# A change to a kernel

A Trainium2 kernel in Tile. Each change is traced through the code before it is run; then its result is given, and at the end why.

## The inputs

From the reference program:

~~~python
kernel_name = 'mk_adj_preln_d2_adj_128_641b36'
def setup_inputs(seed: int = 0):
    np.random.seed(seed)
    _w = jnp.asarray
    def _rec_inputs():
        import jax
        import jax.numpy as jnp
        _gk = jax.random.key(seed)
        x = -0.003407 + 1.001 * jax.random.normal(jax.random.fold_in(_gk, 1), (3327, 128), jnp.float32)
        _a = jax.random.bernoulli(jax.random.fold_in(_gk, 2), 0.00961827, (3327, 3327))
        _a = jnp.logical_or(_a, jnp.swapaxes(_a, -1, -2))
        _a = jnp.logical_or(_a, jnp.eye(3327, dtype=bool))
        _af = _a.astype(jnp.float32)
        _af = _af * jax.random.uniform(jax.random.fold_in(_gk, 3), (3327, 3327), jnp.float32, 0.05, 1)
        adj = _af
        return x, adj
    x, adj = _rec_inputs()
    def _L0_gnn_setup():
        import jax, jax.numpy as jnp
        import numpy as np
        N = 1024
        IN_DIM = 128
        OUT_DIM = 128
        HEADS = 4
        def _gatv2_head(x, A_shape, w1, w2, a, Wlin):
            x1 = x @ w1
            x2 = x @ w2
            E = jax.nn.leaky_relu(x1[:, None, :] + x2[None, :, :], negative_slope=0.01)
            s = E @ a
            s = jnp.tanh(s / 8.0) * 8.0
            s = jnp.exp(s) * A_shape
            s = s / jnp.sum(s, axis=-1, keepdims=True)
            out = s @ x @ Wlin.T
            return jax.nn.leaky_relu(out, negative_slope=0.01)
        key = jax.random.key(seed)
        ks = jax.random.split(key, 7)
        x = jax.random.normal(ks[0], (N, IN_DIM), dtype=jnp.float32)
        A_shape = jax.random.uniform(ks[1], (N, N), dtype=jnp.float32)
        w1 = jax.random.normal(ks[2], (HEADS, IN_DIM, OUT_DIM), dtype=jnp.float32)
        w2 = jax.random.normal(ks[3], (HEADS, IN_DIM, OUT_DIM), dtype=jnp.float32)
        a = jax.random.normal(ks[4], (HEADS, OUT_DIM), dtype=jnp.float32)
        Wlin = jax.random.normal(ks[5], (HEADS, OUT_DIM, IN_DIM), dtype=jnp.float32) * (1.0 / np.sqrt(IN_DIM))
        w = jax.random.normal(ks[6], (OUT_DIM * HEADS, OUT_DIM), dtype=jnp.float32)
        return {'x': x, 'A_shape': A_shape, 'w1': w1, 'w2': w2, 'a': a, 'Wlin': Wlin, 'w': w}
    _L0_gnn_all = _L0_gnn_setup()
    _L0_gnn_in = {k: v for k, v in _L0_gnn_all.items() if k in ('w1', 'w2', 'a', 'Wlin', 'w', )}
    del _L0_gnn_all
    def _L1_gnn_setup():
        import jax, jax.numpy as jnp
        import numpy as np
        N = 8192
        IN_DIM = 128
        OUT_DIM = 128
        EDGE_P = 0.002
        key = jax.random.key(seed)
        k1, k2, k3, k4 = jax.random.split(key, 4)
        H = jax.random.normal(k1, (N, IN_DIM), dtype=jnp.float32)
        A = (jax.random.uniform(k2, (N, N)) < EDGE_P).astype(jnp.float32)
        limit = np.sqrt(6.0 / (IN_DIM + OUT_DIM)).astype(np.float32)
        W = jax.random.uniform(k3, (OUT_DIM, IN_DIM), minval=-limit, maxval=limit, dtype=jnp.float32)
        bound = 1.0 / np.sqrt(IN_DIM)
        b = jax.random.uniform(k4, (OUT_DIM,), minval=-bound, maxval=bound, dtype=jnp.float32)
        return {'H': H, 'A': A, 'W': W, 'b': b}
    _L1_gnn_all = _L1_gnn_setup()
    _L1_gnn_in = {k: v for k, v in _L1_gnn_all.items() if k in ('W', 'b', )}
    del _L1_gnn_all
    return {
        "x": x,
        "adj": adj,
        "L0_gnn_w1": _L0_gnn_in["w1"],
        "L0_gnn_w2": _L0_gnn_in["w2"],
        "L0_gnn_a": _L0_gnn_in["a"],
        "L0_gnn_Wlin": _L0_gnn_in["Wlin"],
        "L0_gnn_w": _L0_gnn_in["w"],
        "L1_gnn_W": _L1_gnn_in["W"],
        "L1_gnn_b": _L1_gnn_in["b"],
    }
~~~

## The kernel

This version passes the check below. Parts that the changes do not touch are left out, as marked.

~~~python
from contextlib import ExitStack
import concourse.bass as bass
import concourse.tile as tile
from concourse import mybir
from concourse.bass import ds
from concourse.masks import make_identity
from concourse._compat import with_exitstack
F32 = mybir.dt.float32
AF = mybir.ActivationFunctionType
OP = mybir.AluOpType
AX = mybir.AxisListType
PSUM = bass.MemoryType.PSUM
P = 128
SLOPE = 0.01
CAP = 8.0
EPS = 1e-5
BANK = 512
# ... lines 18 to 28 left out
def _norm_relu(nc, pool, out, x):
# ... lines 30 to 36 left out
    sq = pool.tile(big, F32, name="ln_sq")
# ... lines 38 to 41 left out
    nc.vector.tensor_scalar(var, sqs, 1.0 / d, EPS, op0=OP.mult, op1=OP.add)
    rstd = pool.tile([P, nb], F32, name="ln_rstd")
    _inv_sqrt(nc, pool, rstd, var)
    nc.vector.scalar_tensor_tensor(out, out, 0.0, rstd[:, :, None].to_broadcast(big), op0=OP.max, op1=OP.mult)
SLOTS = 32
# ... lines 47 to 54 stand in the diff
    H = w1.shape[0]
    NB = NP // P
    BIG = [P, NB, D]
    parts, at = [], 0
    while at < NP:
# ... lines 60 to 66 left out
    with ExitStack() as l0:
        res = l0.enter_context(tc.tile_pool(name="d_res", bufs=1))
        h_sb = res.tile(BIG, F32, name="d_h")
        hT = res.tile([P, NP], F32, name="d_hT")
# ... lines 71 to 76 left out
        sel = res.tile([P, H, 63], F32, name="d_sel")
        nc.scalar.dma_start(w1_sb, w1.rearrange("h k d -> k h d"))
        nc.scalar.dma_start(w_sb, w.rearrange("(h k) d -> k h d", k=P))
        with tc.tile_pool(name="d_pre", bufs=1) as pre, tc.tile_pool(
            name="d_pre_ps", bufs=4, space=PSUM
        ) as pre_ps:
            w2_sb = pre.tile([P, H, D], F32, name="d_w2")
# ... lines 84 to 99 left out
            for b0 in range(0, NB, 4):
# ... lines 101 to 105 left out
                for h in range(H):
                    px = pre_ps.tile([P, BANK], F32, name="d_pre_x")
# ... lines 108 to 114 left out
        ps_tr = l0.enter_context(tc.tile_pool(name="d_ps_tr", bufs=1, space=PSUM))
        ps_acc = l0.enter_context(tc.tile_pool(name="d_ps_acc", bufs=1, space=PSUM))
        x_flat = x_sb.rearrange("p b d -> p (b d)")
        with tc.For_i(0, NB, 1) as ib:
# ... lines 119 to 133 left out
            for h in range(H):
                s = spool.tile([P, NP], F32, name="d_s")
                for c0, width in parts:
# ... lines 137 to 140 left out
                    for m in range(32):
                        rs = []
# ... lines 143 to 180 left out
                po = ps_tr.tile([P, 4, P], F32, name="d_tr")
# ... lines 182 to 193 left out
def _sparse_layers(tc, nc, x, adj, w1, w2, a, wlin, w, gw, gb_sb, gwT, x_sb, dinv, flag, ident, out):
    NP, D = x.shape
    H = w1.shape[0]
    NB = NP // P
    BIG = [P, NB, D]
# ... lines 199 to 209 stand in the diff
        AT_d = dram.tile([NS * NP, 4 * P], F32, name="AT_d")
        w1_sb = res.tile([P, H, D], F32, name="w1_sb")
        w2_sb = res.tile([P, H, D], F32, name="w2_sb")
        wlinT = res.tile([P, H, D], F32, name="wlinT")
        w_sb = res.tile([P, H, D], F32, name="w_sb")
# ... lines 215 to 221 stand in the diff
        qmask = res.tile([P, 8], F32, name="qmask")
        hoff = res.tile([P, 2], F32, name="hoff")
        ones = res.tile([P, P], F32, name="ones")
        lower = res.tile([P, P], F32, name="lower")
        rowid = res.tile([P, 1], F32, name="rowid")
# ... lines 227 to 241 left out
        nc.gpsimd.affine_select(qmask, qmask, [[16, 8]], OP.is_ge, 0.0, base=15, channel_multiplier=-1)
        nc.gpsimd.affine_select(lower, ones, [[1, P]], OP.is_gt, 0.0, base=0, channel_multiplier=-1)
        nc.gpsimd.affine_select(lower[:, HALF:], lower[:, HALF:], [[0, HALF]], OP.is_ge, 0.0, base=-HALF, channel_multiplier=1)
        pa = l0.enter_context(tc.tile_pool(name="pa", bufs=1))
        pb = l0.enter_context(tc.tile_pool(name="pb", bufs=2))
        pat = l0.enter_context(tc.tile_pool(name="pat", bufs=2))
# ... lines 248 to 260 stand in the diff
            nc.vector.tensor_scalar(yi, vi, 1, None, op0=OP.arith_shift_right)
            nc.vector.tensor_scalar(yi, yi, -1.0, float(0x5F3759DF), op0=OP.mult, op1=OP.add)
            yield
            q = pb.tile([P, n], F32, name="q")
# ... lines 265 to 269 left out
        def load(b):
            blks[b].adjb = pa.tile([P, NP], F32, name="adjb")
            nc.sync.dma_start(blks[b].adjb, adj[b * P:(b + 1) * P, :])
        def prep(b, k):
            adjb = blks[b].adjb
            hTb = pb.tile([P, P], F32, name="hTb")
            nc.sync.dma_start(hTb, hT_d[:, b * P:(b + 1) * P])
            csum = pb.tile([P, 4], F32, name="csum")
# ... lines 278 to 286 stand in the diff
                for q in range(n):
# ... lines 288 to 297 stand in the diff
            codes = None
            part = NP // 4
            for sgm in range(64):
                if sgm % 32 == 0:
                    codes = pa.tile([P, 2, part], mybir.dt.uint16, name="codes")
                    for i in range(2):
                        c0 = (sgm // 16 + i) * part
# ... lines 305 to 313 left out
                    tab_at += 4
            while tab_at < NB:
# ... lines 316 to 321 stand in the diff
            nc.vector.tensor_scalar(dv[:, :1], deg, 1.0, None, op0=OP.add)
            nc.vector.tensor_scalar(dv[:, 1:2], dv[:, :1], 0.0, None, op0=OP.is_gt)
            nc.vector.tensor_scalar(dv[:, 2:], dv[:, 1:2], -1.0, 1.0, op0=OP.mult, op1=OP.add)
            nc.vector.scalar_tensor_tensor(dv[:, :1], dv[:, :1], 0.0, dv[:, 2:], op0=OP.max, op1=OP.add)
# ... lines 326 to 335 left out
            lq = pb.tile([P, 4, 8, 16], F32, name="lq", bufs=1)
            nc.vector.tensor_tensor(lq, modsel.rearrange("p (q s) -> p q s", q=8)[:, None].to_broadcast([P, 4, 8, 16]),
# ... lines 338 to 350 stand in the diff
            for r in range(EXTRA // 8):
                top = lists[:, 64 + 8 * r:64 + 8 * r + 8]
# ... lines 353 to 358 left out
            some = pb.tile([P, EXTRA], F32, name="some")
            cnt = pb.tile([P, 1], F32, name="cnt")
            nc.vector.tensor_scalar(some, ext[:, :EXTRA], 0.0, None, op0=OP.is_gt, op1=OP.add, accum_out=cnt)
            nc.vector.tensor_copy(ext[:, 41:42], rowid)
            nc.vector.tensor_copy(ext[:, 42:42 + H], p_all[:, b, H:])
# ... lines 364 to 370 stand in the diff
            nc.vector.tensor_add(end, cnt, ext[:, 40:41])
            yield
            lsum = pb.tile([P, 1], F32, name="lsum")
            nc.vector.tensor_reduce(lsum, lists[:, :64 + EXTRA], AX.X, OP.add)
            miss = pb.tile([P, 1], F32, name="miss")
# ... lines 376 to 381 left out
            oi = pb.tile([P, 2 * OVT * P], F32, name="oi")
            nc.vector.tensor_scalar(oi, iota_e, ext[:, 40:41], None, op0=OP.is_ge)
            yield
            nc.vector.scalar_tensor_tensor(oi, iota_e, end, oi, op0=OP.is_lt, op1=OP.mult)
# ... lines 386 to 392 stand in the diff
            ex = pb.tile([P, 2 * OVT, 48], F32, name="ex")
            nc.scalar.copy(ex, ex_ps)
            yield
            rel = pb.tile([P, 2 * OVT], F32, name="rel")
            nc.vector.tensor_sub(rel, epos, ex[:, :, 40])
            big = [P, 2 * OVT, EXTRA]
            hit = pb.tile(big, F32, name="lq", bufs=1)
            nc.vector.tensor_tensor(hit, rel[:, :, None].to_broadcast(big), iota_e[:, None, :EXTRA].to_broadcast(big), OP.is_equal)
            yield
            nc.vector.tensor_mul(hit, hit, ex[:, :, :EXTRA])
# ... lines 403 to 420 stand in the diff
            nc.scalar.activation(x1n, pm[:, :H * P].rearrange("p (h i) -> p h i", h=H), AF.Copy, scale=-1.0)
            pmx = pb.tile([P, 16, H], F32, name="pmx")
            nc.vector.tensor_tensor(pmx, tmask[:, :, None].to_broadcast([P, 16, H]),
# ... lines 424 to 532 stand in the diff
            nc.vector.tensor_tensor(agn, ag[:, :, :D], rec[:, :, None].to_broadcast([P, 2, D]), OP.mult)
            yield
            yield
            pt = ps_tr.tile([P, 4, P], F32, name="tr")
# ... lines 537 to 545 left out
            po = ps_tr.tile([P, 4, P], F32, name="tr")
# ... lines 547 to 555 left out
            py = ps_tr.tile([P, 4, P], F32, name="tr")
            for h in range(H):
                nc.tensor.matmul(py[:, 0, :], outT[:, h, :], w_sb[:, h, :], start=(h == 0), stop=(h == H - 1))
            xn = pv.tile([P, D], F32, name="xn")
            st = pb.tile([P, 3], F32, name="st")
            nc.vector.scalar_tensor_tensor(xn, x_sb[:, b, :], 1.0, py[:, 0, :], op0=OP.mult, op1=OP.add, accum_out=st[:, :1])
# ... lines 562 to 570 stand in the diff
            nc.vector.tensor_copy(st[:, 2:], k.dv[:, :1])
            yield
            rs = pb.tile([P, 2], F32, name="rs")
            yield from inv_root(rs, st[:, 1:])
            nc.vector.tensor_scalar(cen, cen, 0.0, rs[:, :1], op0=OP.max, op1=OP.mult)
# ... lines 576 to 579 left out
            pt = ps_tr.tile([P, 4, P], F32, name="tr")
# ... lines 581 to 584 left out
            ph1 = ps_tr.tile([P, 4, P], F32, name="tr")
            nc.tensor.matmul(ph1[:, 0, :], sq, gwT, start=True, stop=True)
            nc.vector.tensor_add(cen, ph1[:, 0, :], gb_sb)
            nc.vector.tensor_scalar(x_sb[:, b, :], cen, dinv[:, b:b + 1], None, op0=OP.mult)
            yield
# ... lines 590 to 604 stand in the diff
                    if next(preps[b], "end") == "end":
                        done[b] = NPREP
                    else:
# ... lines 608 to 633 stand in the diff
                hi = min(n, lo + 4)
                eng = nc.scalar if k % 2 else nc.sync
                eng.dma_start(v[:, lo:hi, :w], AT_d[s * NP + (j0 + lo) * P:s * NP + (j0 + hi) * P, :w].rearrange("(j p) i -> p j i", p=P))
# ... lines 637 to 645 stand in the diff
            yield
# ... lines 647 to 653 stand in the diff
            nc.scalar.dma_start(out[rows, :].rearrange("(b p) d -> p b d", p=P), xo)
        def layer1():
# ... lines 656 to 669 stand in the diff
                ending.append(strip_out(s, po))
            for e in ending:
# ... lines 672 to 677 stand in the diff
            nc.gpsimd.affine_select(rq3, ones[:, :1].to_broadcast([P, 8, 16]), [[-1, 8], [-8, 16]], OP.is_equal, 0.0,
                                    base=0, channel_multiplier=1)
            rq = pre.tile([P, 8], F32, name="rq")
            nc.vector.tensor_reduce(rq, rq3, AX.X, OP.add)
            nc.vector.tensor_copy(modsel.rearrange("p (q s) -> p q s", q=8), rq[:, :, None].to_broadcast([P, 8, 16]))
            wlin_sb = pre.tile([P, H, D], F32, name="wlin_sb")
            nc.scalar.dma_start(wlin_sb, wlin.rearrange("h o d -> o h d"))
            a_sb = pre.tile([H, D], F32, name="a_sb")
            nc.scalar.dma_start(a_sb, a)
            gw_sb = pre.tile([P, D], F32, name="gw_sb")
            nc.scalar.dma_start(gw_sb, gw)
# ... lines 689 to 699 stand in the diff
            nc.vector.tensor_copy(aT, pt[:, 1, :H])
            nc.vector.memset(sel, 0.0)
            nc.vector.tensor_scalar(sel[:, :, 31], aT, 1.0 - SLOPE, None, op0=OP.mult)
            wa = pre.tile([P, 3 * H], F32, name="wa")
            prod = pre.tile([P, H, D], F32, name="prod")
            nc.vector.tensor_mul(prod, w2_sb, a_bc)
            nc.vector.tensor_reduce(wa[:, :H], prod, AX.X, OP.add)
            nc.vector.tensor_mul(prod, w1_sb, a_bc)
# ... lines 708 to 715 stand in the diff
            nc.vector.tensor_scalar(tot, tot, 1.0 / D, None, op0=OP.mult)
            nc.vector.tensor_sub(cen, x_sb, tot[:, :, None].to_broadcast(BIG))
            sq = pre.tile(BIG, F32, name="sq")
            nc.scalar.activation(sq, cen, AF.Square)
            var = pre.tile([P, NB], F32, name="var")
            nc.vector.tensor_reduce(var, sq, AX.X, OP.add)
# ... lines 722 to 756 stand in the diff
            n = len(groups)
            for i in range(-1, n + 1):
                if i + 1 < n:
                    b, hb, m = groups[i + 1]
                    ht[i + 1] = stage_t(blks[b], hb, m)
                    slot()
                if 0 <= i < n:
                    b, hb, m = groups[i]
                    rs[i] = stage_z(blks[b], hb, m, ht.pop(i), slot)
# ... lines 766 to 777 stand in the diff
            for _ in lay:
                fetch()
def _dense_layer1(tc, nc, adj, gb_sb, gwT, x_sb, dinv, ident, out):
    NP = adj.shape[0]
    NB = NP // P
    D = gwT.shape[1]
    BIG = [P, NB, D]
    with ExitStack() as l1:
        res = l1.enter_context(tc.tile_pool(name="res1", bufs=1))
# ... lines 787 to 789 left out
        ps_o = l1.enter_context(tc.tile_pool(name="ps_o", bufs=2, space=PSUM))
# ... lines 791 to 793 left out
        for b0 in range(0, NB, 4):
            n = min(4, NB - b0)
            pt = ps_t.tile([P, 4, P], F32, name="pt")
# ... lines 797 to 800 left out
            for k in range(n):
                po = ps_o.tile([P, D], F32, name="po")
# ... lines 803 to 805 left out
        for ib in range(NB):
            adjb = apool.tile([P, NP], F32, name="adj1")
            nc.sync.dma_start(adjb, adj[ib * P:(ib + 1) * P, :])
            po = ps_o.tile([P, D], F32, name="po")
            for j0 in range(0, NB, 4):
                n = min(4, NB - j0)
                pt = ps_t.tile([P, 4, P], F32, name="pt")
# ... lines 813 to 842 left out
):
    nc = tc.nc
    NP, D = x.shape
    NB = NP // P
    BIG = [P, NB, D]
    const = ctx.enter_context(tc.tile_pool(name="const", bufs=1))
    ident = const.tile([P, P], F32, name="ident")
# ... lines 850 to 861 left out
    with tc.tile_pool(name="chk", bufs=1) as chk, tc.tile_pool(name="chk_ps", bufs=1, space=PSUM) as chk_ps:
# ... lines 863 to 872 left out
_N, _D = 3327, 128
_NPAD = 3328
def kernel(x, adj, L0_gnn_w1, L0_gnn_w2, L0_gnn_a, L0_gnn_Wlin, L0_gnn_w, L1_gnn_W, L1_gnn_b):
# ... lines 876 to 891 left out
    for name, v in given.items():
        v = _np.ascontiguousarray(v)
        arrays[f"in_{name}_dram"] = v
        args.append(nc.dram_tensor(f"in_{name}_dram", v.shape, mybir.dt.from_np(v.dtype), kind="ExternalInput").ap())
    args.append(nc.dram_tensor("out_0_dram", (_NPAD, _D), F32, kind="ExternalOutput").ap())
# ... lines 897 to 900 left out
~~~

## The check

Each version is built for the chip and then run in the instruction-level simulator with its race detector on. The run must end, and the outputs must be finite and agree with the reference within bounds. A version can fail by a data race, a semaphore race, a deadlock, NaN or inf, wrong values, a read of memory that it has not written, or a refusal by the build. The simulator fills memory that was never written with NaN and refuses most reads of bytes that still belong to an earlier tile. Tile gives a tile its slot at its first write; tiles of one tag take their slots in the order in which the code first writes them, while other ready work may be reordered; a deadlock over slots is found when the kernel is built.

## Change 1, to the kernel above

~~~diff
--- before.py
+++ after.py
@@ -47,8 +47,10 @@
 EXTRA = 40
 HALF = 64
 OVT = 3
-ROW = 198
+ROW = 720
+UNIT = 240
 FEAT = 64
+PROJ = 208
 WORK = 133
 def _dense_layer0(tc, nc, x, adj, w1, w2, a, wlin, w, x_sb, ident):
     NP, D = x.shape
@@ -199,11 +201,13 @@
     SEG = NP // 64
     NT = 32
     NG = 9
-    NTAB = 2
+    WT = 8
+    NW = NT // WT
+    LATE = 1
     with ExitStack() as l0:
         res = l0.enter_context(tc.tile_pool(name="res", bufs=1))
         dram = l0.enter_context(tc.tile_pool(name="dram", bufs=1, space=bass.MemoryType.DRAM))
-        tables = [dram.tile([2 * (NP + 1), ROW], F32, name=f"table{k}") for k in range(NTAB)]
+        tables = [dram.tile([NP + 1, ROW], F32, name=f"table{k}") for k in range(2)]
         hT_d = dram.tile([P, NP], F32, name="hT_d")
         xn_d = dram.tile([NP, D], F32, name="xn_d")
         NS = -(-NB // 4)
@@ -215,7 +219,7 @@
         sel = res.tile([P, H, 63], F32, name="sel")
         p_all = res.tile([P, NB, 2 * H], F32, name="p_all")
         code = res.tile([P, NP], mybir.dt.uint16, name="code")
-        iota_e = res.tile([P, 2 * OVT * P], F32, name="iota_e")
+        iota_e = res.tile([P, 2 * OVT * P], mybir.dt.uint16, name="iota_e")
         epos = res.tile([P, 2 * OVT], F32, name="epos")
         tmask = res.tile([P, 16], F32, name="tmask")
         modsel = res.tile([P, P], F32, name="modsel")
@@ -248,13 +252,15 @@
         ph = l0.enter_context(tc.tile_pool(name="ph", bufs=2))
         pr = l0.enter_context(tc.tile_pool(name="pr", bufs=2))
         pv = l0.enter_context(tc.tile_pool(name="pv", bufs=1))
+        pe_ = l0.enter_context(tc.tile_pool(name="pe", bufs=2))
         ps_tr = l0.enter_context(tc.tile_pool(name="ps_tr", bufs=2, space=PSUM))
-        ps_z = l0.enter_context(tc.tile_pool(name="ps_z", bufs=3, space=PSUM))
+        ps_z = l0.enter_context(tc.tile_pool(name="ps_z", bufs=2, space=PSUM))
         ps_s = l0.enter_context(tc.tile_pool(name="ps_s", bufs=1, space=PSUM))
-        ps_m = l0.enter_context(tc.tile_pool(name="ps_m", bufs=1, space=PSUM))
         ps_a = l0.enter_context(tc.tile_pool(name="ps_a", bufs=1, space=PSUM))
         class Blk:
             pass
+        def bank():
+            return ps_tr.tile([P, 4, P], F32, name="tr").rearrange("p a b -> p (a b)")
         def inv_root(y, v):
             n = v.shape[1]
             yi, vi = y.bitcast(mybir.dt.int32), v.bitcast(mybir.dt.int32)
@@ -278,9 +284,6 @@
             deg = pb.tile([P, 1], F32, name="deg")
             nc.scalar.activation(adjb, adjb, AF.Copy, accum_out=deg)
             yield
-            tab = tables[b % NTAB]
-            k.tab = tab
-            tab_v = [tab[t0:t0 + NP, :HALF].rearrange("(b p) c -> p b c", p=P) for t0 in (0, NP + 1)]
             def tables_step(j0):
                 n = min(4, NB - j0)
                 pt = ps_tr.tile([P, 4, P], F32, name="tr")
@@ -288,10 +291,8 @@
                     nc.tensor.transpose(pt[:, q, :], adjb[:, (j0 + q) * P:(j0 + q + 1) * P], ident)
                 at = pat.tile([P, 4, P], F32, name="at")
                 nc.scalar.copy(at[:, :n, :], pt[:, :n, :])
-                for hb in range(2):
-                    nc.sync.dma_start(tab_v[hb][:, j0:j0 + n, :], at[:, :n, HALF * hb:HALF * hb + HALF])
                 at0 = (b // 4) * NP
-                nc.sync.dma_start(AT_d[at0 + j0 * P:at0 + (j0 + n) * P, b % 4 * P:b % 4 * P + P].rearrange("(b p) c -> p b c", p=P),
+                nc.scalar.dma_start(AT_d[at0 + j0 * P:at0 + (j0 + n) * P, b % 4 * P:b % 4 * P + P].rearrange("(b p) c -> p b c", p=P),
                                   at[:, :n, :])
             cand = pb.tile([P, 2, 256], F32, name="cand", bufs=1)
             tab_at = 0
@@ -316,6 +317,7 @@
                 tables_step(tab_at)
                 tab_at += 4
                 yield
+            k.turned = True
             if b + 1 < NB:
                 load(b + 1)
             dv = pb.tile([P, 3], F32, name="dv", bufs=4)
@@ -338,13 +340,11 @@
                                     lists[:, :64].rearrange("p (c s) -> p c s", c=4)[:, :, None, :].to_broadcast([P, 4, 8, 16]), OP.mult)
             yield
             yield
-            pm = ps_m.tile([P, BANK], F32, name="pm")
+            pm = bank()
             for c in range(4):
                 nc.tensor.matmul(pm[:, 16 * c:16 * c + 16], lq[:, c].rearrange("p q s -> p (q s)"), tmask, start=True, stop=True)
-            idx = pb.tile([P, 2, 4, 8], mybir.dt.int32, name="idx")
-            for hb in range(2):
-                nc.vector.tensor_scalar(idx[:, hb], pm[:, :64].rearrange("p (c t) -> p c t", c=4)[:, :, 8 * hb:8 * hb + 8],
-                                        -1.0, float(NP + hb * (NP + 1)), op0=OP.mult, op1=OP.add)
+            idx = pb.tile([P, NW, 16], mybir.dt.int32, name="idx")
+            nc.vector.tensor_scalar(idx, pm[:, :64].rearrange("p (c t) -> p c t", c=4), -1.0, float(NP), op0=OP.mult, op1=OP.add)
             k.idx = idx
             yield
             flat = cand.rearrange("p a b -> p (a b)")
@@ -364,7 +364,7 @@
             nc.vector.memset(ext[:, 46:48], 0.0)
             yield
             yield
-            pm = ps_m.tile([P, BANK], F32, name="pm")
+            pm = bank()
             nc.tensor.matmul(pm[:, :1], lower, cnt, start=True, stop=True)
             nc.vector.tensor_add(ext[:, 40:41], pm[:, :1], hoff[:, :1])
             end = pb.tile([P, 1], F32, name="end")
@@ -386,7 +386,7 @@
             k.oi = oi
             yield
             yield
-            pm = ps_m.tile([P, BANK], F32, name="pm")
+            pm = bank()
             ex_ps = pm[:, :2 * OVT * 48].rearrange("p (t c) -> p t c", c=48)
             for t in range(2 * OVT):
                 nc.tensor.matmul(ex_ps[:, t, :], oi[:, t * P:(t + 1) * P], ext, start=True, stop=True)
@@ -403,18 +403,17 @@
             hits = pb.tile([P, 2 * OVT], F32, name="hits")
             nc.vector.tensor_reduce(hits, hit, AX.X, OP.add)
             idxo = pb.tile([P, 2, OVT], mybir.dt.int32, name="idxo")
-            for hb in range(2):
-                nc.vector.tensor_scalar(idxo[:, hb], hits[:, OVT * hb:OVT * hb + OVT], -1.0, float(NP + hb * (NP + 1)),
-                                        op0=OP.mult, op1=OP.add)
+            thirds = float(ROW // UNIT)
+            nc.vector.tensor_scalar(idxo.rearrange("p c t -> p (c t)"), hits, -thirds, thirds * NP, op0=OP.mult, op1=OP.add)
             k.idxo, k.ex = idxo, ex
             k.ready = True
             yield
-            pm = ps_m.tile([P, BANK], F32, name="pm")
+            pm = bank()
             nc.tensor.matmul(pm, hTb, w1_sb.rearrange("p h d -> p (h d)"), start=True, stop=True)
             x1b = pb.tile([P, H * D], F32, name="x1b")
             nc.scalar.copy(x1b, pm)
             yield
-            pm = ps_m.tile([P, BANK], F32, name="pm")
+            pm = bank()
             for h in range(H):
                 nc.tensor.matmul(pm[:, h * P:(h + 1) * P], w1_sb[:, h, :], hTb, start=True, stop=True)
             x1n = pb.tile([P, H, P], F32, name="x1n")
@@ -424,109 +423,130 @@
                                     p_all[:, b, None, :H].to_broadcast([P, 16, H]), OP.mult)
             yield
             yield
-            pm = ps_m.tile([P, BANK], F32, name="pm")
+            pm = bank()
             nc.tensor.matmul(pm[:, :16 * H], modsel, pmx.rearrange("p t h -> p (t h)"), start=True, stop=True)
             pex = pb.tile([P, 16, H], F32, name="pex")
             nc.scalar.copy(pex, pm[:, :16 * H].rearrange("p (t h) -> p t h", h=H))
             k.x1b, k.x1n, k.pex, k.hTb = x1b, x1n, pex, hTb
             yield
-        def gather(k, hb):
-            g = pg.tile([P, NT + OVT, ROW], F32, name="g")
-            for t in range(NT + OVT):
-                at = k.idx[:, hb, t // 8, t % 8:t % 8 + 1] if t < NT else k.idxo[:, hb, t - NT:t - NT + 1]
-                nc.gpsimd.indirect_dma_start(
-                    out=g[:, t, :], out_offset=None, in_=k.tab[:, :],
-                    in_offset=bass.IndirectOffsetOnAxis(ap=at, axis=0))
-            k.g[hb] = g
+        def gather(b, hb, w):
+            k = blks[b]
+            tab = tables[hb]
+            if w == NW:
+                g, n, at, tab = pe_.tile([P, OVT, UNIT], F32, name="ge"), OVT, k.idxo[:, hb], tab.rearrange("r (k u) -> (r k) u", u=UNIT)
+            else:
+                g, n, at = pg.tile([P, WT, ROW], F32, name="g"), WT, k.idx[:, w, WT * hb:WT * hb + WT]
+            for t in range(n):
+                nc.gpsimd.indirect_dma_start(out=g[:, t, :], out_offset=None, in_=tab[:, :],
+                                             in_offset=bass.IndirectOffsetOnAxis(ap=at[:, t:t + 1], axis=0))
+            k.g[hb, w] = g
+        def weights(b, hb):
+            assert blks[b].turned
+            c0 = b % 4 * P + HALF * hb
+            nc.sync.dma_start(tables[hb][:NP, :HALF].rearrange("(p r) c -> p r c", p=P),
+                              AT_d[b // 4 * NP:(b // 4 + 1) * NP, c0:c0 + HALF].rearrange("(p r) c -> p r c", p=P))
         def stage_t(k, hb, m):
-            nk = 4 if m < 8 else OVT
-            g = k.g[hb]
+            if m < 8:
+                return None
+            g = k.g[hb, NW]
             pt = ps_tr.tile([P, 4, P], F32, name="tr")
-            for q in range(nk):
-                nc.tensor.transpose(pt[:, q, :], g[:, m * 4 + q, FEAT:FEAT + D], ident)
-            hte = ph.tile([P, 4, P], F32, name="hte")
-            nc.scalar.copy(hte[:, :nk, :], pt[:, :nk, :])
+            for q in range(OVT):
+                nc.tensor.transpose(pt[:, q, :], g[:, q, FEAT:FEAT + D], ident)
+            hte = ph.tile([P, 4, P], F32, name="hte", bufs=1)
+            nc.scalar.copy(hte[:, :OVT, :], pt[:, :OVT, :])
             return hte
         def stage_z(k, hb, m, hte, slot):
             n = 4 * P if m < 8 else OVT * P
-            he = hte.rearrange("p a b -> p (a b)")[:, :n]
             out = []
-            for h in range(H):
-                z = ps_z.tile([P, BANK], F32, name="z")
-                r = pr.tile([P, BANK], F32, name=f"r{h}")
+            for hp in range(2):
+                z = ps_z.tile([P, 2, BANK], F32, name="z")
+                r = pr.tile([P, 2, BANK], F32, name=f"r{hp}")
+                for i in range(2):
+                    h = 2 * hp + i
+                    if m == 8:
+                        nc.tensor.matmul(z[:, i, :n], w2_sb[:, h, :], hte.rearrange("p a b -> p (a b)")[:, :n], start=True, stop=False)
+                        nc.tensor.matmul(z[:, i, :n], k.x1b[:, h * D:(h + 1) * D], k.oi[:, hb * n:(hb + 1) * n], start=False, stop=True)
+                    else:
+                        g = k.g[hb, m // 2]
+                        for q in range(4):
+                            nc.tensor.transpose(z[:, i, q * P:(q + 1) * P], g[:, m % 2 * 4 + q, PROJ + h * D:PROJ + (h + 1) * D], ident)
+                    if i == 0:
+                        slot()
                 if m == 8:
-                    nc.tensor.matmul(z[:, :n], w2_sb[:, h, :], he, start=True, stop=False)
-                    nc.tensor.matmul(z[:, :n], k.x1b[:, h * D:(h + 1) * D], k.oi[:, hb * n:(hb + 1) * n], start=False, stop=True)
-                    nc.scalar.activation(r[:, :n], z[:, :n], AF.Relu)
+                    nc.scalar.activation(r[:, :, :n], z[:, :, :n], AF.Relu)
                 else:
                     r0 = HALF * hb + 32 * (m % 2)
-                    nc.tensor.matmul(z[:, :n], w2_sb[:, h, :], he, start=True, stop=True)
-                    nc.vector.tensor_tensor(r.rearrange("p (i s) -> p i s", s=16), z.rearrange("p (i s) -> p i s", s=16),
-                                            k.x1n[:, h, r0:r0 + 32, None].to_broadcast([P, 32, 16]), OP.max)
+                    nc.vector.tensor_tensor(r.rearrange("p h (i s) -> p h i s", s=16), z.rearrange("p h (i s) -> p h i s", s=16),
+                                            k.x1n[:, 2 * hp:2 * hp + 2, r0:r0 + 32, None].to_broadcast([P, 2, 32, 16]), OP.max)
                 out.append(r)
                 slot()
             return out
         def stage_r(k, hb, m, rs):
             n = 4 * P if m < 8 else OVT * P
-            if m == 0:
+            at = m % 2
+            if at == 0:
                 k.s = ps_s.tile([P, BANK], F32, name="s")
             for h in range(H):
-                nc.tensor.matmul(k.s[32 * h:32 * h + 32, :n], sel[:, h, 31 - m:63 - m], rs[h][:, :n],
-                                 start=(m == 0), stop=(m == 8))
-        def finish(b, k, hb):
-            g = k.g[hb]
+                nc.tensor.matmul(k.s[32 * h:32 * h + 32, :n], sel[:, h, 31 - at:63 - at], rs[h // 2][:, h % 2, :n],
+                                 start=(at == 0), stop=(at == 1 or m == 8))
+        def finish(k, hb, w):
+            g, s = k.g.pop((hb, w)), k.s
+            nt, nk, nm = (WT, 4, 2) if w < NW else (OVT, OVT, 1)
             ssb = ph.tile([P, BANK], F32, name="ssb", bufs=1)
-            nc.scalar.copy(ssb, k.s)
+            nc.scalar.copy(ssb[:, :nk * P], s[:, :nk * P])
+            if w < NW:
+                wq = pb.tile([P, WT, 8], F32, name="wq")
+                diag = bass.AP(g.tensor, g.offset, [list(g.ap[0]), [ROW + 8, 8], [1, 8]])
+                nc.vector.tensor_tensor(wq, diag, qmask[:, None, :].to_broadcast([P, WT, 8]), OP.mult)
             yield
             yield
             pt = ps_tr.tile([P, 4, P], F32, name="tr")
-            for q in range(4):
+            for q in range(nk):
                 nc.tensor.transpose(pt[:, q, :], ssb[:, q * P:(q + 1) * P], ident)
-            sc = pb.tile([P, NT + OVT, H], F32, name="sc")
-            own = g[:, :, FEAT + D:FEAT + D + H]
-            pv4 = pt.rearrange("p k (h m) -> p m k h", m=32)
-            nc.vector.tensor_tensor(sc[:, :NT].rearrange("p (m k) h -> p m k h", k=4), pv4[:, :8],
-                                    own[:, :NT].rearrange("p (m k) h -> p m k h", k=4), OP.add)
-            nc.vector.tensor_tensor(sc[:, NT:], pv4[:, 8, :OVT], own[:, NT:], OP.add)
-            nc.vector.tensor_tensor(sc[:, :NT].rearrange("p (c t) h -> p c (t h)", c=4), sc[:, :NT].rearrange("p (c t) h -> p c (t h)", c=4),
-                                    k.pex[:, None, 8 * hb:8 * hb + 8].rearrange("p o t h -> p o (t h)").to_broadcast([P, 4, 8 * H]), OP.add)
-            nc.vector.tensor_add(sc[:, NT:], sc[:, NT:], k.ex[:, OVT * hb:OVT * hb + OVT, 42:42 + H])
-            yield
-            th = pb.tile([P, NT + OVT, H], F32, name="th")
-            nc.scalar.activation(th, sc, AF.Tanh, scale=1.0 / CAP)
-            pe = pb.tile([P, NT + OVT, H], F32, name="pe")
-            nc.scalar.activation(pe, th, AF.Exp, scale=CAP)
-            yield
-            wq = pb.tile([P, NT, 8], F32, name="wq", bufs=1)
-            diag = bass.AP(g.tensor, g.offset, [list(g.ap[0]), [8 * ROW, 4], [ROW + 8, 8], [1, 8]])
-            nc.vector.tensor_tensor(wq.rearrange("p (c t) q -> p c t q", c=4), diag,
-                                    qmask[:, None, None, :].to_broadcast([P, 4, 8, 8]), OP.mult)
-            yield
-            wt = pv.tile([P, NT, H, 8], F32, name="wt", bufs=2)
-            for t in range(0, NT, 16):
-                nc.vector.tensor_tensor(wt[:, t:t + 16], pe[:, t:t + 16, :, None].to_broadcast([P, 16, H, 8]),
-                                        wq[:, t:t + 16, None, :].to_broadcast([P, 16, H, 8]), OP.mult)
+            sc = pb.tile([P, WT, H], F32, name="sc")
+            nc.vector.tensor_tensor(sc[:, :nt].rearrange("p (m k) h -> p m k h", m=nm),
+                                    pt.rearrange("p k (h m) -> p m k h", m=32)[:, :nm, :nk],
+                                    g[:, :, FEAT + D:FEAT + D + H].rearrange("p (m k) h -> p m k h", m=nm), OP.add)
+            nc.vector.tensor_add(sc[:, :nt], sc[:, :nt], k.pex[:, 8 * hb:8 * hb + 8] if w < NW else
+                                 k.ex[:, OVT * hb:OVT * hb + OVT, 42:42 + H])
+            yield
+            th = pb.tile([P, WT, H], F32, name="th")
+            nc.scalar.activation(th[:, :nt], sc[:, :nt], AF.Tanh, scale=1.0 / CAP)
+            pe = pb.tile([P, WT, H], F32, name="pe")
+            nc.scalar.activation(pe[:, :nt], th[:, :nt], AF.Exp, scale=CAP)
+            yield
+            if w == 0:
+                k.ag = ps_a.tile([P, 2, 256], F32, name="ag")
+            ag = k.ag
+            if w < NW:
+                wt = pv.tile([P, WT, H, 8], F32, name="wt", bufs=2)
+                nc.vector.tensor_tensor(wt, pe[:, :, :, None].to_broadcast([P, WT, H, 8]),
+                                        wq[:, :, None, :].to_broadcast([P, WT, H, 8]), OP.mult)
                 yield
+                yield
+                for t in range(WT):
+                    u, cg = t // 4, t % 4
+                    nc.tensor.matmul(ag[32 * cg:32 * cg + 32, u, :WORK], wt[:, t].rearrange("p h q -> p (h q)"),
+                                     g[:, t, FEAT:FEAT + WORK], start=(w == 0 and t < 4), stop=False, skip_group_check=True)
+                allow("g")
+                return
             am = pb.tile([P, OVT, HALF], F32, name="am", bufs=1)
             wo = pv.tile([P, OVT, 8, H, 8], F32, name="wo")
             for t in range(OVT):
-                nc.vector.scalar_tensor_tensor(am[:, t, :], iota_e[:, :HALF], k.ex[:, OVT * hb + t, 41:42], g[:, NT + t, :HALF],
+                nc.vector.scalar_tensor_tensor(am[:, t, :], iota_e[:, :HALF], k.ex[:, OVT * hb + t, 41:42], g[:, t, :HALF],
                                                op0=OP.is_equal, op1=OP.mult)
-                nc.vector.tensor_tensor(wo[:, t], pe[:, NT + t, None, :, None].to_broadcast([P, 8, H, 8]),
+                nc.vector.tensor_tensor(wo[:, t], pe[:, t, None, :, None].to_broadcast([P, 8, H, 8]),
                                         am[:, t].rearrange("p (g q) -> p g q", q=8)[:, :, None, :].to_broadcast([P, 8, H, 8]), OP.mult)
                 yield
-            ag = ps_a.tile([P, 2, 256], F32, name="ag")
-            for t in range(NT):
-                c, u, cg = t // 8, (t // 4) % 2, t % 4
-                nc.tensor.matmul(ag[32 * cg:32 * cg + 32, u, :WORK], wt[:, t].rearrange("p h q -> p (h q)"),
-                                 g[:, t, FEAT:FEAT + WORK], start=(t < 4), stop=False, skip_group_check=True)
-                if t % 8 == 7:
-                    yield
+            yield
             for t in range(OVT):
                 for u in range(2):
                     nc.tensor.matmul(ag[:, u, :WORK], wo[:, t, 4 * u:4 * u + 4].rearrange("p g h q -> p (g h q)"),
-                                     g[:, NT + t, FEAT:FEAT + WORK], start=False, stop=(t == OVT - 1), skip_group_check=True)
-            allow()
+                                     g[:, t, FEAT:FEAT + WORK], start=False, stop=(t == OVT - 1), skip_group_check=True)
+            allow("ge")
+            tails.append(close(k, hb))
+        def close(k, hb):
+            ag, b = k.ag, k.b
             rec = pv.tile([P, 2], F32, name="rec")
             nc.vector.reciprocal(rec, ag[:, :, WORK - 1])
             agn = pv.tile([P, 2, D], F32, name="agn")
@@ -562,9 +582,9 @@
             nc.sync.dma_start(xn_d[b * P:(b + 1) * P, :], xn)
             yield
             nc.vector.tensor_scalar(st[:, :1], st[:, :1], -1.0 / D, None, op0=OP.mult)
-            cen = pv.tile([P, D], F32, name="cen1")
+            two = pv.tile([P, 2, D], F32, name="agn")
+            cen, sq = two[:, 0], two[:, 1]
             nc.vector.tensor_scalar(cen, xn, st[:, :1], None, op0=OP.add)
-            sq = pv.tile([P, D], F32, name="sq1")
             nc.vector.scalar_tensor_tensor(sq, cen, 1.0, cen, op0=OP.mult, op1=OP.mult, accum_out=st[:, 1:2])
             yield
             nc.vector.tensor_scalar(st[:, 1:2], st[:, 1:2], 1.0 / D, EPS, op0=OP.mult, op1=OP.add)
@@ -590,15 +610,15 @@
         blks = []
         for b in range(NB):
             k = Blk()
-            k.g, k.ready = {}, False
+            k.g, k.b, k.ready, k.turned = {}, b, False, False
             blks.append(k)
         NPREP = 59
         SLOTP = 6 * 2 * NG
         AHEAD = 0.5
         preps = [prep(b, blks[b]) for b in range(NB)]
         done = [0] * NB
-        state = {"slot": 0, "fetched": 0, "limit": 3}
-        ends = []
+        state = {"slot": 0, "fetched": 0, "g": 4, "ge": 2}
+        ends, tails = [], []
         def advance(upto):
             for b in range(NB):
                 while done[b] < NPREP and b * NPREP + done[b] < upto:
@@ -608,26 +628,34 @@
                         done[b] += 1
                         assert done[b] < NPREP
         def fetch():
-            while state["fetched"] < min(state["limit"], 2 * NB) and blks[state["fetched"] // 2].ready:
-                gather(blks[state["fetched"] // 2], state["fetched"] % 2)
+            while state["fetched"] < len(fetches):
+                b, hb, w = fetches[state["fetched"]]
+                kind = "ge" if b < NB and w == NW else "g"
+                if state[kind] == 0 or (b < NB and not blks[b].ready):
+                    return
+                state[kind] -= 1
+                if b == NB:
+                    strip(*pieces[w])
+                else:
+                    gather(b, hb, w)
+                    if w == LATE and b + hb > 0 and b + hb < NB:
+                        weights(b + hb, 1 - hb)
                 state["fetched"] += 1
-            while 2 * NB <= state["fetched"] < min(state["limit"], 2 * NB + len(pieces)):
-                strip(*pieces[state["fetched"] - 2 * NB])
-                state["fetched"] += 1
-        def allow():
-            state["limit"] += 1
+        def allow(kind):
+            state[kind] += 1
         def slot():
             state["slot"] += 1
             t = state["slot"] / SLOTP
-            while ends and next(ends[0], "end") == "end":
-                ends.pop(0)
+            for todo in (tails, ends):
+                while todo and next(todo[0], "end") == "end":
+                    todo.pop(0)
             advance(NPREP * (1 + t + min(1.0, t) * AHEAD))
             fetch()
-        PIECE = 13
+        PIECE = 11
         pieces = [(s, j0, min(PIECE, NB - j0)) for s in range(NS) for j0 in range(0, NB, PIECE)]
         strips = {}
         def strip(s, j0, n):
-            g = pg.tile([P, NT + OVT, ROW], F32, name="g")
+            g = pg.tile([P, WT, ROW], F32, name="g")
             v = g.rearrange("p t c -> p (t c)")[:, :n * 4 * P].rearrange("p (j i) -> p j i", j=n)
             w = min(4, NB - 4 * s) * P
             for k, lo in enumerate(range(0, n, 4)):
@@ -637,9 +665,9 @@
             strips[s, j0] = v
         def strip_out(s, po):
             n = min(4, NB - 4 * s)
-            ot = ph.tile([P, 4, P], F32, name="hte")
+            ot = ph.tile([P, 4, P], F32, name="hte", bufs=1)
             nc.scalar.copy(ot[:, :n, :], po[:, :n * P].rearrange("p (b i) -> p b i", b=n))
-            xo = pr.tile([P, BANK], F32, name="r0").rearrange("p (b d) -> p b d", b=4)[:, :n]
+            xo = pr.tile([P, 2, BANK], F32, name="r0")[:, 0].rearrange("p (b d) -> p b d", b=4)[:, :n]
             rows = slice(4 * s * P, (4 * s + n) * P)
             nc.sync.dma_start(xo, xn_d[rows, :].rearrange("(b p) d -> p b d", p=P))
             yield
@@ -647,7 +675,7 @@
             pt = ps_tr.tile([P, 4, P], F32, name="tr")
             for k in range(n):
                 nc.tensor.transpose(pt[:, k, :], ot[:, k, :], ident)
-            t = pr.tile([P, BANK], F32, name="r1").rearrange("p (b d) -> p b d", b=4)[:, :n]
+            t = pr.tile([P, 2, BANK], F32, name="r1")[:, 0].rearrange("p (b d) -> p b d", b=4)[:, :n]
             nc.vector.tensor_add(t, pt[:, :n, :], x_sb[:, 4 * s:4 * s + n, :])
             nc.vector.tensor_tensor(t, t, dinv[:, 4 * s:4 * s + n, None].to_broadcast([P, n, D]), OP.mult)
             nc.vector.scalar_tensor_tensor(xo, t, 0.0, xo, op0=OP.max, op1=OP.add)
@@ -656,14 +684,14 @@
             ending = []
             for s in range(NS):
                 w = min(4, NB - 4 * s) * P
-                po = ps_z.tile([P, BANK], F32, name="z")
+                po = ps_z.tile([P, 2, BANK], F32, name="z")[:, 0]
                 for j in range(NB):
                     if j == NB - 1 and s == 0:
                         yield "all"
                     nc.tensor.matmul(po[:, :w], x_sb[:, j, :], strips[s, j - j % PIECE][:, j % PIECE, :w],
                                      start=(j == 0), stop=(j == NB - 1))
                     if j % PIECE == PIECE - 1 or j == NB - 1:
-                        allow()
+                        allow("g")
                     while ending and next(ending[0], "end") == "end":
                         ending.pop(0)
                     yield "one"
@@ -672,6 +700,7 @@
                 for _ in e:
                     pass
         groups = [(b, hb, m) for b in range(NB) for hb in range(2) for m in range(NG)]
+        fetches = [(b, hb, w) for b in range(NB) for hb in range(2) for w in range(NW + 1)] + [(NB, 0, i) for i in range(len(pieces))]
         with tc.tile_pool(name="pre", bufs=1) as pre:
             load(0)
             rq3 = pre.tile([P, 8, 16], F32, name="rq3")
@@ -689,11 +718,11 @@
             a_bc = pre.tile([P, H, D], F32, name="a_bc")
             nc.scalar.dma_start(a_bc, a[None, :, :].to_broadcast([P, H, D]))
             aT = pre.tile([P, H], F32, name="aT")
-            pt = ps_z.tile([P, BANK], F32, name="z").rearrange("p (h i) -> p h i", h=H)
+            pt = ps_z.tile([P, 2, BANK], F32, name="z")[:, 0].rearrange("p (h i) -> p h i", h=H)
             for h in range(H):
                 nc.tensor.transpose(pt[:, h, :], wlin_sb[:, h, :], ident)
             nc.vector.tensor_copy(wlinT, pt)
-            pt = ps_z.tile([P, BANK], F32, name="z").rearrange("p (h i) -> p h i", h=H)
+            pt = ps_z.tile([P, 2, BANK], F32, name="z")[:, 0].rearrange("p (h i) -> p h i", h=H)
             nc.tensor.transpose(pt[:, 0, :], gw_sb, ident)
             nc.tensor.transpose(pt[:, 1, :H], a_sb, ident[:H, :H])
             nc.vector.tensor_copy(gwT, pt[:, 0, :])
@@ -708,8 +737,6 @@
             nc.vector.tensor_reduce(wa[:, H:2 * H], prod, AX.X, OP.add)
             nc.vector.tensor_scalar(wa[:, 2 * H:], wa[:, H:2 * H], SLOPE, None, op0=OP.mult)
             nc.vector.tensor_scalar(wa[:, :H], wa[:, :H], SLOPE, None, op0=OP.mult)
-            hq = pre.tile([P, NB, ROW - FEAT], F32, name="hq")
-            nc.vector.memset(hq[:, :, P:], 1.0)
             cen = pre.tile(BIG, F32, name="cen")
             tot = pre.tile([P, NB], F32, name="tot")
             nc.vector.tensor_reduce(tot, x_sb, AX.X, OP.add)
@@ -722,35 +749,40 @@
             nc.vector.tensor_scalar(var, var, 1.0 / D, EPS, op0=OP.mult, op1=OP.add)
             rstd = pre.tile([P, NB], F32, name="rstd")
             _inv_sqrt(nc, pre, rstd, var)
-            hT = pre.tile([P, NP], F32, name="hT")
             zero = pre.tile([1, ROW], F32, name="zero")
             nc.vector.memset(zero, 0.0)
-            tab = tables[0]
-            for t0 in (0, NP + 1):
-                nc.scalar.dma_start(tab[t0 + NP:t0 + NP + 1, :], zero)
+            for tab in tables:
+                nc.scalar.dma_start(tab[NP:NP + 1, :], zero)
             for b0 in range(0, NB, 4):
                 n = min(4, NB - b0)
-                own = hq[:, b0:b0 + n]
-                nc.vector.scalar_tensor_tensor(own[:, :, :P], cen[:, b0:b0 + n], 0.0,
+                img = pre.tile([P, 4, ROW - FEAT], F32, name="img", bufs=2)
+                nc.gpsimd.memset(img[:, :n, P + H:PROJ - FEAT], 1.0)
+                nc.vector.scalar_tensor_tensor(img[:, :n, :P], cen[:, b0:b0 + n], 0.0,
                                                rstd[:, b0:b0 + n, None].to_broadcast([P, n, D]), op0=OP.max, op1=OP.mult)
-                pt = ps_z.tile([P, BANK], F32, name="z").rearrange("p (h i) -> p h i", h=4)
+                pt = ps_z.tile([P, 2, BANK], F32, name="z")
                 for k in range(n):
-                    nc.tensor.transpose(pt[:, k, :], hq[:, b0 + k, :P], ident)
-                nc.scalar.copy(hT[:, b0 * P:(b0 + n) * P], pt[:, :n, :].rearrange("p a b -> p (a b)"))
-                px = ps_z.tile([P, BANK], F32, name="z")[:, :12 * H].rearrange("p (k c) -> p k c", k=4)
+                    nc.tensor.transpose(pt[:, 0, k * P:(k + 1) * P], img[:, k, :P], ident)
+                hT = pre.tile([P, BANK], F32, name="hT", bufs=2)
+                nc.scalar.copy(hT[:, :n * P], pt[:, 0, :n * P])
+                px = pt[:, 1, :12 * H].rearrange("p (k c) -> p k c", k=4)
                 for k in range(n):
-                    nc.tensor.matmul(px[:, k, :], hT[:, (b0 + k) * P:(b0 + k + 1) * P], wa, start=True, stop=True)
-                nc.vector.tensor_copy(own[:, :, P:P + H], px[:, :n, :H])
+                    nc.tensor.matmul(px[:, k, :], hT[:, k * P:(k + 1) * P], wa, start=True, stop=True)
+                nc.vector.tensor_copy(img[:, :n, P:P + H], px[:, :n, :H])
                 nc.scalar.copy(p_all[:, b0:b0 + n, :], px[:, :n, H:])
-                for t0 in (0, NP + 1):
-                    nc.sync.dma_start(tab[t0 + b0 * P:t0 + (b0 + n) * P, FEAT:].rearrange("(b p) c -> p b c", p=P), own)
-                nc.scalar.dma_start(hT_d[:, b0 * P:(b0 + n) * P], hT[:, b0 * P:(b0 + n) * P])
+                for k0 in range(0, n, 2):
+                    m = min(2, n - k0)
+                    pz = ps_z.tile([P, 2, BANK], F32, name="z")
+                    for k in range(m):
+                        nc.tensor.matmul(pz[:, k, :], hT[:, (k0 + k) * P:(k0 + k + 1) * P], w2_sb.rearrange("p h d -> p (h d)"),
+                                         start=True, stop=True)
+                    nc.scalar.copy(img[:, k0:k0 + m, PROJ - FEAT:], pz[:, :m, :])
+                for tab in tables:
+                    nc.sync.dma_start(tab[b0 * P:(b0 + n) * P, FEAT:].rearrange("(b p) c -> p b c", p=P), img[:, :n, :])
+                nc.scalar.dma_start(hT_d[:, b0 * P:(b0 + n) * P], hT[:, :n * P])
             advance(NPREP)
-            for t0 in (0, NP + 1):
-                to, of = [t[t0:t0 + NP, FEAT:].rearrange("(p r) c -> p r c", p=P) for t in (tables[1], tables[0])]
-                nc.sync.dma_start(to, of)
-                nc.scalar.dma_start(tables[1][t0 + NP:t0 + NP + 1, :], zero)
-        pg = l0.enter_context(tc.tile_pool(name="pg", bufs=3))
+            for hb in range(2):
+                weights(0, hb)
+        pg = l0.enter_context(tc.tile_pool(name="pg", bufs=4))
         with tc.manual_schedule():
             fetch()
             ht, rs = {}, {}
@@ -766,12 +798,12 @@
                 if 0 <= i - 1 < n:
                     b, hb, m = groups[i - 1]
                     stage_r(blks[b], hb, m, rs.pop(i - 1))
-                    if m == NG - 1:
-                        ends.append(finish(b, blks[b], hb))
+                    if m % 2 or m == NG - 1:
+                        ends.append(finish(blks[b], hb, m // 2))
                     slot()
             lay = layer1()
             todo = "one"
-            while ends:
+            while ends or tails:
                 slot()
                 if todo == "one":
                     todo = next(lay)
~~~

### Trace

1. Hunks in order.
- Constants: `ROW` 720, `UNIT` 240, `PROJ` 208, `WT` 8, `NW` 4, `LATE` 1; two tables `[NP+1, 720]`, one per half.
- `iota_e` becomes uint16.
- New pool `pe`; `z` becomes two banks at bufs 2; `ps_m` goes, `pm` takes tag `tr`.
- `prep`: table writes removed, `AT_d` store on the scalar queue, `turned`, `idx` `[P,4,16]`, `idxo` scaled by 3.
- `gather` per window; new `weights` copy from `AT_d` to `tables[hb]`.
- `stage_z` transposes gathered projections; `stage_r` groups of two; `finish` per window; `close` split off.
- `cen`, `sq` share tag `agn`.
- Credits `g` 4, `ge` 2; list `tails`; `PIECE` 11; `hte` bufs 1.
- Prologue: `img`, small `hT`, `pz`; `pg` bufs 4; drain loop.

2. Space. PSUM: `tr` 2 + `z` 2×2 + `s` 1 + `ag` 1 = 8 banks, exactly full. SBUF: `pg` goes from 83,160 to 92,160 B and `pe` adds 5,760. `iota_e`, `hte`, `cen1`/`sq1`, `wt`, `wq`, `sc`/`th`/`pe` give back about 13,900. Net growth is under 1 KiB. In `pre`, `img` 20,992 + `hT` 4,096 replace 13,936 + 13,312. The full total cannot be formed.

3. Is every table byte written before a gather? `img` has 656 columns: 0:128 by the norm, 128:132 from `px`, 132:144 by `memset(img[:, :n, P + H:PROJ - FEAT], 1.0)`, 144:656 from `pz` (512). They go to `FEAT:` of both tables, for b0 = 0 to 24 (last n = 2). Row 3328 gets `zero`. Columns 0:64 come from `weights(0, hb)`, traced after `advance(NPREP)`. Column `FEAT + 132` holds 1.0, the denominator read as `WORK - 1`. Coverage is complete.

4. Prologue PSUM. `pt` holds one `z` slot; `pz` for k0 = 0 takes the other; k0 = 2 reuses the slot of `pt`, whose readers stand above it. The four `start=True` matmuls into `px` clear bits only, and nothing accumulates there, which the Trainium skill (PSUM — Partial Sum Buffer) gives as safe. The GpSimd memset targets SBUF.

5. Indices. Old: tile t used `idx[:, hb, t//8, t%8]`, `pm` column 16c + 8hb + t%8. New: `idx[:, w, 8*hb + t]`, the same column with c = w and no half offset, since `tables[hb]` selects the half. `idxo` = 3·(3328 − hits), at most 9,984, below 9,987 rows. It picks columns 0:240 of the row, and `ge` is read up to column 197. `diag` steps 728, last element 7·728 + 7 = 5,103 < 5,760, within the partition.

6. Scores. `stage_z` takes `g[hb, m//2]`, tile `m%2*4+q`, columns `PROJ + h*D`: the transpose of h·w2, equal to the old matmul. Each head has its own bank. `stage_r` opens at `at == 0` on quadrant h, landing the score on row 32h + at; m = 8 has at = 0, start and stop, n = 384, and `ssb` copies 384. `[:, :nm, :nk]` maps t = 4m + k, matching `g`. For `ag`, w = 0, t = 0..3 clear the four quadrants, t = 4..7 overwrite columns u = 1, and all later matmuls add.

7. Are `k.s` and `k.ag` captured in time? `finish` binds `k.s`, and `close` binds `k.ag`, at its first step. An iteration has 1 + 4 + 1 = 6 slots; iteration i ends at slot 6(i+1). A window `finish` has 6 yields and ends on its 7th step. `finish(0,0,3)` starts at slot 54 and ends at 60. In that same slot `finish(0,0,4)` starts and copies the m = 8 `s`; `k.s` is next replaced at 66. It has 8 yields and ends at 68; `close` binds `k.ag` at 69 and traces `rec` and `agn` there. The next `finish` starts at 72 and allocates `ag` at 76. Both single slots are read first.

8. Credits. The first `fetch` takes (0,0,0..3) and `ge`. Then (0,1,0) at slot 24, (0,1,1) at 36, (0,1,2) at 48, (0,1,3) and (0,1,4) at 60. First uses are iterations 9, 11, 13, 15 and `stage_t` in 16, all later. (1,0,0) comes at 78, where `upto` = 59·2.083 = 122.9 > 118, so block 1 is ready. Each `allow` follows the last matmul on its `g`, and credits equal bufs (4, 2), so no slot waits on a later instruction.

9. Does `weights` overwrite a table still in use? Fetch (b,0,1) writes `tables[1]` for block b, after all five gathers of (b−1,1) and before (b,1,0). Fetch (b,1,1) writes `tables[0]` for b+1, after (b,0,4) and before (b+1,0,0). (0,0) is skipped, and (25,1) is excluded by `b + hb < NB`. These DMAs run on different queues, and the Trainium skill (DMA: Bandwidth & Descriptors) gives no order without a completion wait. The wait comes from Tile's tracking of the pool tiles `tables[hb]` and `AT_d`, which each access names, in the trace order just shown.

10. Can `assert blks[b].turned` fail? For (b,0,1) the block is `ready`, set after `turned`. For (b,1,1), b ≥ 1: slot 108b + 36 gives `done[b+1]` of at least 50; eleven printed yields lie between `turned` and `ready`, five from `ready` on, so at most 42 of at most 58 precede `turned`. For b = 0: `upto` = 88.5, `done[1]` = 30. The yields in lines 305–313 and 326–358 that decide this are left out.

11. Tag `tr` with two slots. Each `pm` has its reader before the next yield: `idx`, `ext[:, 40:41]`, `ex`, `x1b`, `x1n`, `pex`. So do `pt` in `stage_t` and `finish`, and `py`, `ph1`. The readers of `pt` and `po` in `close` are left out. `two` takes the `agn` slot after `py`, downstream of the uses of `agn`; `cen` is written before `sq` reads it.

12. Layer 1. 11·512 = 5,632 ≤ 5,760; pieces start at 0, 11, 22 (n = 4). The four window finishes of (25,1) release pieces 0 to 3 before the drain loop needs them. `yield "all"` holds j = 25 until `tails` is empty; `finish` appends `close` in the step in which it ends, so the loop cannot exit early. `po` of s and s+1 use the two `z` slots, and `ot` copies s at j = 0 of s+1.

13. Operands. `iota_e` tops out at 767 and VectorE converts uint16 on read; its writer is left out. The max in `stage_z` has one PSUM input, with three free dims.

14. Weighing. No printed line leads to a failure. Open points: the `turned` assert at slot 36, the SBUF total, the uint16 writer, each a build refusal and each resting on omitted lines. The riskiest new access is `weights` rewriting `tables[hb][:NP, :HALF]` between gathers, closed by `weights(b + hb, 1 - hb)` under `w == LATE`. The version is expected to pass.

Verdict before the run: it passes the check (chance of passing: 66 in 100).

### Result

The version passed the check. It also gave the right result on a Trainium2 chip.

## Why change 1 passed

A near version deadlocked:

~~~text
DeadlockException: Deadlock detected!
Tile g_32974 (needed by I-32976, InstDMACopy from kernel.py::664) is waiting for a slot of tag 'g' (without tag= or offset=, a tile's tag is its name) of pool 'pg' (bufs=4); all of that tag's slots are held by g_32860, g_32864, g_32968, g_32970.
If the tiles on a line above must be live at the same time, raise bufs= for their tag or give some of them another tag.
  line 931, in kernel: with _tile.TileContext(nc) as tc:
~~~

From that version to this one:

~~~diff
--- before.py
+++ after.py
@@ -631,5 +631,5 @@
             while state["fetched"] < len(fetches):
                 b, hb, w = fetches[state["fetched"]]
-                kind = "ge" if w == NW else "g"
+                kind = "ge" if b < NB and w == NW else "g"
                 if state[kind] == 0 or (b < NB and not blks[b].ready):
                     return
@@ -682,5 +682,5 @@
             nc.scalar.dma_start(out[rows, :].rearrange("(b p) d -> p b d", p=P), xo)
         def layer1():
-            ending, used = [], 0
+            ending = []
             for s in range(NS):
                 w = min(4, NB - 4 * s) * P
@@ -691,8 +691,6 @@
                     nc.tensor.matmul(po[:, :w], x_sb[:, j, :], strips[s, j - j % PIECE][:, j % PIECE, :w],
                                      start=(j == 0), stop=(j == NB - 1))
-                    used += j % PIECE == PIECE - 1 or j == NB - 1
-                    if s > 0 or j == NB - 1:
-                        state["g"] += used
-                        used = 0
+                    if j % PIECE == PIECE - 1 or j == NB - 1:
+                        allow("g")
                     while ending and next(ending[0], "end") == "end":
                         ending.pop(0)
~~~

The weak place is the credit count for tag `g`. Both `gather` and `strip` allocate `g` from `pg` (bufs=4). The rule comes from the code: `state["g"]` starts at 4, each `g` tile spends one credit, and `allow("g")` follows that tile's last matmul, so no load waits on a later instruction. For `b == NB`, `w` is a piece index, 0 to 20. `kind = "ge" if b < NB and w == NW else "g"` keeps piece 4 on the `g` credit.

The near version had `"ge" if w == NW`. Piece 4 spent a spare `ge` credit but took a `g` slot, so five tiles could be outstanding. Its `state["g"] += used` then returned three credits at once at `j == NB - 1`. The message shows four holders and a fifth tile waiting.

The ids fit pieces 3 and 4 (g_32860, g_32864), then 5, 6 and 7 (g_32968, g_32970, g_32974). I-32976 is likely the `nc.scalar` load of piece 7. It stands ahead of `nc.scalar.copy(ot...)`, which feeds the `strip_out` transposes, and those precede the matmuls that free piece 3. The message does not name this cycle. Either change (the `kind` line, or the credit return in `layer1`) applied alone: not run. The near version's build produced no program.

The trace in hindsight. The forecast was right. Step 8 decided it: credits equal bufs, and each `allow` follows the last matmul. That holds only because of `b < NB` in `kind`, which no step tested. Step 12 followed pieces 0 to 3 and stopped before piece 4, where `w == NW`. Step 14 named `weights` as the riskiest access, while the near version broke on the `g` credits. Steps 2, 10, 11 and 13 rested on left-out lines. The pass settles the SBUF total, the `turned` assert at slot 36, the `tr` readers in `close` and the uint16 `iota_e`; the chip run also gave the right result.

To carry over. Where one fetch list serves two kinds of item and hand-kept credits stand for pool slots, check for every index value that the credit spent belongs to the tag actually allocated. Run the list past the value at which the reused index equals the special case.
